# Hand-synchronised five-engine pipeline for an adaLN block: gated linear scan, then an eight-expert thresholded MoE

A Trainium2 kernel in raw Bass, reviewed for correctness before it was run.

## The reference

~~~python
import numpy as np
import jax
import jax.numpy as jnp
def _softmax(x, axis=-1):
    return jax.nn.softmax(x, axis=axis)
def _gelu(x):
    return jax.nn.gelu(x, approximate=True)
def _silu(x):
    return jax.nn.silu(x)
def _sigmoid(x):
    return jax.nn.sigmoid(x)
def _layernorm(x, axis=-1, eps=1e-05):
    m = jnp.mean(x, axis=axis, keepdims=True)
    v = jnp.var(x, axis=axis, keepdims=True)
    return (x - m) / jnp.sqrt(v + eps)
def _scatter_add(tgt, idx, src, axis=0):
    return tgt.at[idx].add(src)
def _segment_sum(src, seg, n):
    return jax.ops.segment_sum(src, seg, n)
kernel_name = 'mk_adaln_d1_jaxref_r8_0735a8'
def setup_inputs(seed: int=0):
    np.random.seed(seed)
    _w = jnp.asarray
    def _L0_attn_setup():
        import jax, jax.numpy as jnp
        import numpy as np
        B, T, D = (4, 512, 128)
        def _ssm(v, A, C):
            decay = jax.nn.sigmoid(A)
            vT = jnp.swapaxes(v, 0, 1)
            def step(h, vt):
                h = decay * h + vt
                return (h, h)
            h0 = jnp.zeros(vT.shape[1:], dtype=v.dtype)
            _, hs = jax.lax.scan(step, h0, vT)
            return jnp.swapaxes(hs, 0, 1) * C
        key = jax.random.key(seed)
        ks = jax.random.split(key, 7)
        s_in = 1.0 / np.sqrt(D)
        return {'x': jax.random.normal(ks[0], (B, T, D), dtype=jnp.float32), 'W_in': jax.random.uniform(ks[1], (D, 2 * D), jnp.float32, -s_in, s_in), 'b_in': jax.random.uniform(ks[2], (2 * D,), jnp.float32, -s_in, s_in), 'A': jax.random.normal(ks[3], (D,), dtype=jnp.float32), 'C': jax.random.normal(ks[4], (D,), dtype=jnp.float32), 'W_out': jax.random.uniform(ks[5], (D, D), jnp.float32, -s_in, s_in), 'b_out': jax.random.uniform(ks[6], (D,), jnp.float32, -s_in, s_in)}
    _L0_attn_in = _L0_attn_setup()
    def _L0_ffn_setup():
        import jax, jax.numpy as jnp
        import numpy as np
        THRESHOLD = 0.1
        key = jax.random.key(seed)
        k1, k2, k3 = jax.random.split(key, 3)
        B, S, D, E = (4, 512, 128, 8)
        inputs = jax.random.normal(k1, (B, S, D), dtype=jnp.float32)
        gate_w = jax.random.normal(k2, (D, E), dtype=jnp.float32) * 0.02
        gate_b = jnp.zeros((E,), dtype=jnp.float32)
        expert_w = jax.random.normal(k3, (E, D, D), dtype=jnp.float32) * 0.02
        expert_b = jnp.zeros((E, D), dtype=jnp.float32)
        return {'inputs': inputs, 'gate_w': gate_w, 'gate_b': gate_b, 'expert_w': expert_w, 'expert_b': expert_b}
    _L0_ffn_in = _L0_ffn_setup()
    _L0_c = _w((lambda *s: np.random.randn(*s).astype(np.float32) * 0.05)(8, 128))
    _L0_wmod = _w((lambda *s: np.random.randn(*s).astype(np.float32) * 0.05)(128, 6 * 128) * 128 ** (-0.5))
    _d = {'L0_attn_x': _L0_attn_in['x'], 'L0_attn_W_in': _L0_attn_in['W_in'], 'L0_attn_b_in': _L0_attn_in['b_in'], 'L0_attn_A': _L0_attn_in['A'], 'L0_attn_C': _L0_attn_in['C'], 'L0_attn_W_out': _L0_attn_in['W_out'], 'L0_attn_b_out': _L0_attn_in['b_out'], 'L0_ffn_gate_w': _L0_ffn_in['gate_w'], 'L0_ffn_gate_b': _L0_ffn_in['gate_b'], 'L0_ffn_expert_w': _L0_ffn_in['expert_w'], 'L0_ffn_expert_b': _L0_ffn_in['expert_b'], 'L0_c': _L0_c, 'L0_wmod': _L0_wmod}
    _x0 = _d['L0_attn_x']
    _d['L0_attn_x'] = jax.random.normal(jax.random.fold_in(jax.random.key(seed), 1), (8, 1024, 128), dtype=_x0.dtype)
    del _x0
    return _d
def reference(L0_attn_x, L0_attn_W_in, L0_attn_b_in, L0_attn_A, L0_attn_C, L0_attn_W_out, L0_attn_b_out, L0_ffn_gate_w, L0_ffn_gate_b, L0_ffn_expert_w, L0_ffn_expert_b, L0_c, L0_wmod):
    def _L0_attn_ref(x, W_in, b_in, A, C, W_out, b_out):
        import jax, jax.numpy as jnp
        import numpy as np
        B, T, D = (4, 512, 128)
        def _ssm(v, A, C):
            decay = jax.nn.sigmoid(A)
            vT = jnp.swapaxes(v, 0, 1)
            def step(h, vt):
                h = decay * h + vt
                return (h, h)
            h0 = jnp.zeros(vT.shape[1:], dtype=v.dtype)
            _, hs = jax.lax.scan(step, h0, vT)
            return jnp.swapaxes(hs, 0, 1) * C
        proj = x @ W_in + b_in
        v, gate = jnp.split(proj, 2, axis=-1)
        gate = jax.nn.sigmoid(gate)
        y = gate * _ssm(v, A, C)
        return y @ W_out + b_out
    def _L0_ffn_ref(inputs, gate_w, gate_b, expert_w, expert_b):
        import jax, jax.numpy as jnp
        import numpy as np
        THRESHOLD = 0.1
        d = inputs.shape[-1]
        x = inputs.reshape(-1, d)
        gate_logits = jax.nn.softmax(x @ gate_w + gate_b, axis=-1)
        selected = (gate_logits >= THRESHOLD).astype(x.dtype)
        weights = gate_logits * selected
        wsum = jnp.sum(weights, axis=-1, keepdims=True)
        weights = weights / jnp.where(wsum == 0, jnp.ones_like(wsum), wsum)
        E = expert_w.shape[0]
        out = jnp.zeros((x.shape[0], expert_w.shape[-1]), dtype=x.dtype)
        for e in range(E):
            out = out + weights[:, e:e + 1] * (x @ expert_w[e] + expert_b[e])
        return out.reshape(*inputs.shape[:-1], out.shape[-1])
    x = L0_attn_x
    mod = (_silu(L0_c) @ L0_wmod).reshape(L0_c.shape[0], 6, 1, -1)
    sa, ca, ga, sb, cb, gb = (mod[:, 0], mod[:, 1], mod[:, 2], mod[:, 3], mod[:, 4], mod[:, 5])
    ga = (2 * (ga >= 0) - 1) * jnp.maximum(jnp.abs(ga), 0.25)
    gb = (2 * (gb >= 0) - 1) * jnp.maximum(jnp.abs(gb), 0.25)
    h = _layernorm(x, axis=-1) * (1 + ca) + sa
    x = x + ga * _L0_attn_ref(h, L0_attn_W_in, L0_attn_b_in, L0_attn_A, L0_attn_C, L0_attn_W_out, L0_attn_b_out)
    h = _layernorm(x, axis=-1) * (1 + cb) + sb
    x = x + gb * _L0_ffn_ref(h, L0_ffn_gate_w, L0_ffn_gate_b, L0_ffn_expert_w, L0_ffn_expert_b)
    return x
_drawn_inputs = setup_inputs
def setup_inputs(seed=0):
    import zlib
    import numpy as np
    out = dict(_drawn_inputs(seed))
    spreads = {'L0_ffn_gate_b': (0.0, 0.8), 'L0_ffn_expert_b': (0.0, 0.777)}
    factors = {'L0_attn_b_in': 3.692, 'L0_attn_b_out': 4.289, 'L0_ffn_gate_w': 4.616}
    for name, (base, spread) in spreads.items():
        noise = np.random.default_rng([zlib.crc32(name.encode()), seed]).standard_normal(out[name].shape)
        drawn = base * np.exp(spread * noise) if base else spread * noise
        out[name] = jnp.asarray(drawn.astype(out[name].dtype))
    for name, factor in factors.items():
        out[name] = (out[name] * factor).astype(out[name].dtype)
    return out
~~~

## The kernel

A first version; none has passed the check yet.

The kernel computes the whole block over 16 groups of 512 tokens, software-pipelined so that one step runs the scan layer of group s+2, the router of group s+1 and the experts of group s. Twelve middle steps run as a three-trip hardware loop of four; the rest are unrolled. C and the attention output gate `ga` are folded into weights. Expert products use float32r high/low splits, broadcast biases use three-way bf16 splits, and every dependency is a counted semaphore.

~~~python
from contextlib import ExitStack
import concourse.bass as bass
from concourse import mybir
F32 = mybir.dt.float32
F32R = mybir.dt.float32r
BF16 = mybir.dt.bfloat16
I32 = mybir.dt.int32
ALU = mybir.AluOpType
ACT = mybir.ActivationFunctionType
AX = mybir.AxisListType
P = 128
TILES = 4
GROUP = TILES * P
LN_EPS = 1e-5
THRESHOLD = 0.1
GATE_FLOOR = 0.25
RSQRT_SEED = float(0x5F3759DF)
SLOTS = 4
RING = 4
HALVES = 8
DVE_HALF = 7
PART = 32
def adaln_kernel(nc, x_d, w_in_d, b_in_d, a_d, c_skip_d, w_out_d, b_out_d, gate_w_d, gate_b_d,
                 expert_w_d, expert_b_d, cond_d, wmod_d, out_d):
    batches, seq, d = x_d.shape
    experts = gate_w_d.shape[1]
    groups = batches * seq // GROUP
    per_batch = seq // GROUP
    assert d == P and experts == 8 and per_batch == 2 and groups % SLOTS == 0
    TE = TILES * experts
    first_looped, looped = 1, groups - SLOTS
    x_g = x_d.rearrange("b t d -> (b t) d").rearrange("(g j p) d -> g p j d", j=TILES, p=P)
    out_g = out_d.rearrange("b t d -> (b t) d").rearrange("(g j p) d -> g p j d", j=TILES, p=P)
    with ExitStack() as ctx:
        def sb(name, shape, dt=F32):
            return ctx.enter_context(nc.sbuf_tensor(name, shape, dt))
        def bank(name):
            return ctx.enter_context(nc.psum_tensor(name, [P, 512], F32))
        def sem(name):
            return ctx.enter_context(nc.semaphore(name))
        ident = sb("ident", [P, P])
        w_in = sb("w_in", [P, 2 * P])
        wmod = sb("wmod", [P, 6 * P])
        w_out = sb("w_out", [P, P])
        w_outc = sb("w_outc", [P, P])
        w_outg = sb("w_outg", [P, batches, P])
        gate_w = sb("gate_w", [P, experts])
        gate_b = sb("gate_b", [P, experts])
        expert_w = sb("expert_w", [P, experts * P])
        expert_w_hi = sb("expert_w_hi", [P, experts * P], F32R)
        expert_w_lo = sb("expert_w_lo", [P, experts * P], F32R)
        expert_b = sb("expert_b", [3 * TE, TILES * P])
        expert_b_parts = sb("expert_b_parts", [3 * TE, TILES * P], F32R)
        cond = sb("cond", [batches, P])
        cond_tanh = sb("cond_tanh", [batches, P])
        cond_silu2 = sb("cond_silu2", [batches, P])
        silu_t = sb("silu_t", [P, batches])
        mod_cols = sb("mod_cols", [P, 4, batches])
        a_col = sb("a_col", [P, 1])
        c_col = sb("c_col", [P, 1])
        c_half = sb("c_half", [P, 1])
        b_gate = sb("b_gate", [P, 1])
        b_gate_half = sb("b_gate_half", [P, 1])
        decay = sb("decay", [P, 1])
        a_tanh = sb("a_tanh", [P, 1])
        b_v_row = sb("b_v_row", [1, P])
        b_out_row = sb("b_out_row", [batches, P])
        res_row = sb("res_row", [1, P])
        res_rows = sb("res_rows", [batches, P])
        res_row_mid = sb("res_row_mid", [1, P])
        res_rows_mid = sb("res_rows_mid", [batches, P])
        b_v_parts = sb("b_v_parts", [3 * PART, P], BF16)
        ones_bf = sb("ones_bf", [3 * PART, GROUP], BF16)
        gab_parts = sb("gab_parts", [3 * PART, P], BF16)
        pick_bf = sb("pick_bf", [3 * PART, batches, P], BF16)
        pick = sb("pick", [batches, batches, P])
        g_abs = sb("g_abs", [batches, 2 * P])
        g_sign = sb("g_sign", [batches, 2 * P])
        g_rows = sb("g_rows", [batches, 2 * P])
        gb_all = sb("gb_all", [P, batches, P])
        x_in = sb("x_in", [P, SLOTS, GROUP])
        x1 = sb("x1", [P, SLOTS, GROUP])
        xn1 = sb("xn1", [P, 2, GROUP])
        xn2 = sb("xn2", [P, 2, GROUP])
        h1_t = sb("h1_t", [P, 2, GROUP])
        h2_t = sb("h2_t", [P, 2, GROUP])
        h2_hi = sb("h2_hi", [P, 2, GROUP], F32R)
        h2_lo = sb("h2_lo", [P, 2, GROUP], F32R)
        hs = sb("hs", [P, 2, GROUP])
        gate_th = sb("gate_th", [P, 2, GROUP])
        y_t = sb("y_t", [P, 2, GROUP])
        bn1 = sb("bn1", [P, TILES, 6])
        bn2 = sb("bn2", [P, TILES, 6])
        mean_var = sb("mean_var", [P, 2 * TILES, 2])
        var_e = sb("var_e", [P, 2 * TILES])
        half_bits = sb("half_bits", [P, 2 * TILES], I32)
        guess = sb("guess", [P, 2 * TILES])
        guess_t = sb("guess_t", [P, 2 * TILES])
        rstd = sb("rstd", [P, 2, 2 * TILES])
        neg_mean = sb("neg_mean", [P, 2, 2 * TILES])
        logit = sb("logit", [P, TILES, experts])
        l_max = sb("l_max", [P, TILES])
        l_sub = sb("l_sub", [P, TILES, experts])
        l_exp = sb("l_exp", [P, TILES, experts])
        l_sum = sb("l_sum", [P, TILES])
        keep = sb("keep", [P, TILES, experts])
        w_sum = sb("w_sum", [P, TILES])
        w_inv = sb("w_inv", [P, TILES])
        w_kept = sb("w_kept", [P, TILES, experts])
        wts = sb("wts", [P, 2, TILES, experts])
        w_parts = sb("w_parts", [P, 3, TE], F32R)
        w_parts_t = sb("w_parts_t", [3 * TE, 2, P], F32R)
        z = sb("z", [P, 2, TILES, experts, P])
        mix = sb("mix", [P, 2, TILES, P])
        mix_g = sb("mix_g", [P, 2, TILES, P])
        ring = [bank(f"ring{r}") for r in range(RING)]
        bank_a = bank("bank_a")
        bank_b = bank("bank_b")
        bank_v = bank("bank_v")
        bank_g = bank("bank_g")
        cond_in = sem("cond_in")
        early_in = sem("early_in")
        late_in = sem("late_in")
        bias_in = sem("bias_in")
        zeroed = sem("zeroed")
        ident_zero = sem("ident_zero")
        ident_ready = sem("ident_ready")
        lo_ready = sem("lo_ready")
        tanh_ready = sem("tanh_ready")
        silu_ready = sem("silu_ready")
        hi_ready = sem("hi_ready")
        gb_ready = sem("gb_ready")
        picks_ready = sem("picks_ready")
        silu2_ready = sem("silu2_ready")
        mod_ready = sem("mod_ready")
        guarded = sem("guarded")
        v_bias_ready = sem("v_bias_ready")
        outw_ready = sem("outw_ready")
        bias_parts_ready = sem("bias_parts_ready")
        prep_step = sem("prep_step")
        silu_t_done = sem("silu_t_done")
        mod_done = sem("mod_done")
        ga_done = sem("ga_done")
        gb_done = sem("gb_done")
        x_loaded = sem("x_loaded")
        x_ready = sem("x_ready")
        bn_done = sem("bn_done")
        stats_done = sem("stats_done")
        root_step = sem("root_step")
        rstd_ready = sem("rstd_ready")
        xn1_ready = sem("xn1_ready")
        xn2_ready = sem("xn2_ready")
        xt_ready = sem("xt_ready")
        h1_ready = sem("h1_ready")
        v_ready = sem("v_ready")
        g_ready = sem("g_ready")
        scan_done = sem("scan_done")
        gate_done = sem("gate_done")
        y_ready = sem("y_ready")
        o_ready = sem("o_ready")
        x1_ready = sem("x1_ready")
        x1t_ready = sem("x1t_ready")
        h2_ready = sem("h2_ready")
        h2_split = sem("h2_split")
        logit_ready = sem("logit_ready")
        logit_read = sem("logit_read")
        router_step = sem("router_step")
        sub_ready = sem("sub_ready")
        exp_ready = sem("exp_ready")
        w_ready = sem("w_ready")
        wp_ready = sem("wp_ready")
        wt_ready = sem("wt_ready")
        wt_copied = sem("wt_copied")
        bias_ready = sem("bias_ready")
        e_ready = [sem(f"e_ready{r}") for r in range(RING)]
        e_used = [sem(f"e_used{r}") for r in range(RING)]
        pair_added = sem("pair_added")
        chain_step = sem("chain_step")
        mix_step = sem("mix_step")
        mix_ready = sem("mix_ready")
        mixg_ready = sem("mixg_ready")
        out_ready = sem("out_ready")
        out_sent = sem("out_sent")
        block = ctx.enter_context(nc.Block())
        def steps(eng, step, first, last):
            for s in range(first, first_looped):
                step(s, 0)
            with eng.Fori(0, looped // SLOTS) as i:
                for s in range(first_looped, first_looped + SLOTS):
                    step(s, i)
            for s in range(first_looped + looped, last + 1):
                step(s, 0)
        def wait_apart(eng, *waits):
            waits = [(semaphore, v if isinstance(v, int) else eng.snap(v)) for semaphore, v in waits]
            eng.wait_ge(ident_ready, 1)
            for semaphore, value in waits:
                eng.wait_ge(semaphore, value)
        def tile(buf, slot, j):
            return buf[:, slot, j * P:(j + 1) * P]
        def by_tile(ap):
            return ap.rearrange("p (j n) -> p j n", j=TILES)
        def slot_of(buf, g):
            if isinstance(g, int):
                return by_tile(buf[:, g % SLOTS, :])
            return buf[:, bass.ds(g % SLOTS, 1), :].rearrange("p s (j n) -> p (s j) n", j=TILES)
        @block.sync
        def _(sp):
            def arrived(g):
                sp.wait_ge(x_loaded, 16 * (g + 1))
                sp.sem_inc(x_ready, 1)
            def load(g):
                sp.dma_start(slot_of(x_in, g), x_g[g]).then_inc(x_loaded, 16)
            def refill(g):
                arrived(g + SLOTS - 1)
                wait_apart(sp, (x1_ready, g + 1))
                sp.dma_start(slot_of(x_in, g), x_g[g + SLOTS]).then_inc(x_loaded, 16)
            def store(g):
                wait_apart(sp, (out_ready, g + 1), (out_sent, 16 * g))
                sp.dma_start(out_g[g], slot_of(x1, g)).then_inc(out_sent, 16)
            load(0)
            sp.dma_start(cond[:, :], cond_d).then_inc(cond_in, 16)
            sp.dma_start(wmod[:, :], wmod_d).then_inc(cond_in, 16)
            sp.dma_start(w_in[:, :], w_in_d).then_inc(early_in, 16)
            for g in range(1, SLOTS):
                arrived(g - 1)
                load(g)
            head = 3
            for g in range(head):
                refill(g)
            with sp.Fori(0, groups - SLOTS - head) as g:
                store(g)
                refill(g + head)
            arrived(groups - 1)
            sp.sem_inc(x_ready, 1)
            with sp.Fori(groups - SLOTS - head, groups) as g:
                store(g)
            sp.wait_ge(out_sent, 16 * groups)
        @block.gpsimd
        def _(pool):
            nc.gpsimd.memset(ident[:, :], 0.0).then_inc(ident_zero, 1)
            nc.gpsimd.memset(expert_b[:, :], 0.0).then_inc(zeroed, 1)
            pool.wait_ge(ident_zero, 1)
            nc.gpsimd.affine_select(out=ident[:, :], in_=ident[:, :], compare_op=ALU.not_equal,
                                    fill=1.0, base=0, pattern=[[-1, P]],
                                    channel_multiplier=1).then_inc(ident_ready, 1)
            nc.gpsimd.memset(b_v_parts[:, :], 0.0)
            nc.gpsimd.memset(gab_parts[:, :], 0.0)
            nc.gpsimd.memset(ones_bf[:, :], 1.0)
            nc.gpsimd.memset(pick_bf[:, :, :], 0.0).then_inc(zeroed, 1)
            def norm(src, slot_src, dst, pair, col):
                for j in range(TILES):
                    last = nc.gpsimd.tensor_scalar(
                        tile(dst, pair % 2, j), tile(src, slot_src, j),
                        neg_mean[:, pair % 2, col + j:col + j + 1],
                        rstd[:, pair % 2, col + j:col + j + 1], ALU.add, ALU.mult)
                return last
            def step(s, i):
                q = SLOTS * i
                g1, g0, gt = s + 1, s, s - 1
                if g1 < groups:
                    pool.wait_ge(rstd_ready, g1 + 3 + q)
                if 0 <= g1 < groups:
                    if g1 >= 2:
                        wait_apart(pool, (x1t_ready, g1 - 1 + q))
                    norm(x1, g1 % SLOTS, xn2, g1, 0).then_inc(xn2_ready, 1)
                if 0 <= gt < groups:
                    wait_apart(pool, (mix_ready, gt + 1 + q))
                    if gt == 0:
                        pool.wait_ge(gb_ready, 1)
                    b = gt // per_batch + (SLOTS // per_batch) * i
                    nc.gpsimd.tensor_tensor(
                        mix_g[:, gt % 2], mix[:, gt % 2],
                        gb_all[:, bass.ds(b, 1), :].to_broadcast([P, TILES, P]),
                        ALU.mult).then_inc(mixg_ready, 1)
                if 0 <= g1 + 2 < groups:
                    if g1 >= 0:
                        wait_apart(pool, (xt_ready, g1 + 1 + q))
                    norm(x_in, (g1 + 2) % SLOTS, xn1, g1, TILES).then_inc(xn1_ready, 1)
                if 0 <= g0 < groups:
                    zs = z[:, g0 % 2]
                    for t in range(3):
                        for k in (2 * t, 2 * t + 1):
                            pool.wait_ge(e_used[k % RING], 2 * g0 + k // RING + 1 + 2 * q)
                        nc.gpsimd.tensor_tensor(zs[:, t, 0:4, :], zs[:, t, 0:4, :], zs[:, t, 4:8, :],
                                                ALU.add).then_inc(pair_added, 1)
                        if t == 1:
                            pool.wait_ge(pair_added, 4 * g0 + 2 + 4 * q)
                            nc.gpsimd.tensor_tensor(zs[:, 0:2, 0:2, :], zs[:, 0:2, 0:2, :],
                                                    zs[:, 0:2, 2:4, :], ALU.add).then_inc(pair_added, 1)
                if s == -3:
                    pool.wait_ge(hi_ready, 1)
                    nc.gpsimd.tensor_tensor(expert_w_lo[:, :], expert_w[:, :],
                                            expert_w_hi[:, :].bitcast(F32),
                                            ALU.subtract).then_inc(lo_ready, 1)
            steps(pool, step, -3, groups)
        @block.scalar
        def _(act):
            def column(v):
                return v.rearrange("(p o) -> p o", o=1)
            def row(v):
                return v.rearrange("(o n) -> o n", o=1)
            act.dma_start(a_col[:, :], column(a_d)).then_inc(early_in, 16)
            act.dma_start(b_gate[:, :], column(b_in_d[P:2 * P])).then_inc(early_in, 16)
            act.dma_start(c_col[:, :], column(c_skip_d)).then_inc(early_in, 16)
            act.dma_start(b_v_row[:, :], row(b_in_d[0:P])).then_inc(early_in, 16)
            act.dma_start(b_out_row[:, :], row(b_out_d).to_broadcast([batches, P])).then_inc(early_in, 16)
            act.dma_start(w_out[:, :], w_out_d).then_inc(late_in, 16)
            act.dma_start(gate_w[:, :], gate_w_d).then_inc(late_in, 16)
            act.dma_start(gate_b[:, :], row(gate_b_d).to_broadcast([P, experts])).then_inc(late_in, 16)
            for h in range(2):
                act.dma_start(
                    expert_w[:, h * 512:(h + 1) * 512].rearrange("p (e n) -> p e n", e=4),
                    expert_w_d[4 * h:4 * h + 4].rearrange("e d n -> d e n")).then_inc(late_in, 16)
            act.wait_ge(cond_in, 32)
            act.wait_ge(early_in, 16 * 6)
            nc.scalar.activation(cond_tanh[:, :], cond[:, :], ACT.Tanh, scale=0.5)
            nc.scalar.activation(a_tanh[:, :], a_col[:, :], ACT.Tanh, scale=0.5)
            nc.scalar.mul(b_gate_half[:, :], b_gate[:, :], 0.5)
            nc.scalar.mul(c_half[:, :], c_col[:, :], 0.5).then_inc(tanh_ready, 1)
            act.wait_ge(silu_t_done, 1)
            nc.scalar.mul(silu_t[:, :], bank_a[:, 0:batches], 0.5).then_inc(silu_ready, 1)
            act.wait_ge(zeroed, 1)
            for part in range(3):
                for t in range(TILES):
                    r = part * TE + t * experts
                    act.dma_start(expert_b[r:r + experts, t * P:(t + 1) * P], expert_b_d).then_inc(bias_in, 16)
            def late_prep():
                act.wait_ge(late_in, 16 * 5)
                nc.scalar.copy(expert_w_hi[:, :], expert_w[:, :]).then_inc(hi_ready, 1)
                act.wait_ge(bias_in, 16 * 3 * TILES)
                nc.scalar.copy(expert_b_parts[:, :], expert_b[:, :]).then_inc(hi_ready, 1)
                act.wait_ge(gb_done, 1)
                for h in range(2):
                    last = nc.scalar.copy(gb_all[:, 4 * h:4 * h + 4, :],
                                          ring[2 + h][:, :].rearrange("p (b n) -> p b n", b=4))
                last.then_inc(gb_ready, 1)
            def mod(k, b):
                return mod_cols[:, k, bass.ds(b, 1)]
            def weigh(g0, k, q):
                r, t, h = k % RING, k // 2, k % 2
                act.wait_ge(e_ready[r], 2 * g0 + k // RING + 1 + 2 * q)
                for e in range(4 * h, 4 * h + 4):
                    last = nc.scalar.activation(
                        z[:, g0 % 2, t, e, :], ring[r][:, (e % 4) * P:(e % 4 + 1) * P], ACT.Copy,
                        scale=wts[:, g0 % 2, t, e:e + 1])
                last.then_inc(e_used[r], 1)
            def step(s, i):
                q = SLOTS * i
                g2, g1, g0 = s + 2, s + 1, s
                bq = (SLOTS // per_batch) * i
                A, B, E = 0 <= g2 < groups, 0 <= g1 < groups, 0 <= g0 < groups
                if E:
                    act.wait_ge(wt_ready, g0 + 1 + q)
                    if g0 >= 1:
                        act.wait_ge(bias_ready, g0 - 1 + q)
                    nc.scalar.copy(w_parts_t[:, g0 % 2, :], bank_g[0:3 * TE, 0:P]).then_inc(wt_copied, 1)
                if A:
                    if g2 == 0:
                        act.wait_ge(mod_ready, 1)
                    if g2 >= 2:
                        wait_apart(act, (xt_ready, g2 + 1 + q), (g_ready, g2 - 1 + q))
                    else:
                        act.wait_ge(xt_ready, g2 + 1)
                    b = g2 // per_batch + bq
                    nc.scalar.activation(h1_t[:, g2 % 2, :], bank_a[:, :], ACT.Identity,
                                         bias=mod(0, b), scale=mod(1, b)).then_inc(h1_ready, 1)
                if s == -2:
                    late_prep()
                if E:
                    act.wait_ge(w_ready, g0 + 1 + q)
                    if g0 >= 1:
                        act.wait_ge(mix_ready, g0 - 1 + q)
                    weigh(g0, 0, q)
                if B:
                    if g1 >= 2:
                        wait_apart(act, (x1t_ready, g1 + 1 + q), (h2_split, g1 - 1 + q),
                                   (e_ready[RING - 1], 2 * g1 - 2 + 2 * q))
                    else:
                        act.wait_ge(x1t_ready, g1 + 1)
                    b = g1 // per_batch + bq
                    nc.scalar.activation(h2_hi[:, g1 % 2, :], bank_b[:, :], ACT.Identity,
                                         bias=mod(2, b), scale=mod(3, b))
                    nc.scalar.activation(h2_t[:, g1 % 2, :], bank_b[:, :], ACT.Identity,
                                         bias=mod(2, b), scale=mod(3, b)).then_inc(h2_ready, 1)
                if E:
                    weigh(g0, 1, q)
                if A:
                    act.wait_ge(g_ready, g2 + 1 + q)
                    if g2 >= 2:
                        act.wait_ge(y_ready, g2 - 1 + q)
                    nc.scalar.activation(gate_th[:, g2 % 2, :], bank_g[:, :], ACT.Tanh,
                                         bias=b_gate_half[:, 0:1], scale=0.5).then_inc(gate_done, 1)
                if E:
                    weigh(g0, 2, q)
                if B:
                    act.wait_ge(sub_ready, g1 + 1 + q)
                    nc.scalar.activation(l_exp[:, :, :], l_sub[:, :, :], ACT.Exp).then_inc(exp_ready, 1)
                if E:
                    for k in range(3, DVE_HALF):
                        weigh(g0, k, q)
            steps(act, step, -2, groups - 1)
        @block.vector
        def _(dve):
            vec = nc.vector
            made = [0]
            def prep(ins):
                made[0] += 1
                ins.then_inc(prep_step, 1)
                dve.wait_ge(prep_step, made[0])
            def split_rows(src, rest, mid, dst, n):
                prep(vec.tensor_copy(dst[0:n, :], src))
                prep(vec.tensor_tensor(rest, src, dst[0:n, :], ALU.subtract))
                prep(vec.tensor_copy(dst[PART:PART + n, :], rest))
                prep(vec.tensor_copy(mid, dst[PART:PART + n, :]))
                prep(vec.tensor_tensor(rest, rest, mid, ALU.subtract))
                return vec.tensor_copy(dst[2 * PART:2 * PART + n, :], rest)
            def picks():
                one_hot = ident[0:batches, 0:batches].unsqueeze(2).to_broadcast([batches, batches, P])
                dve.wait_ge(ident_ready, 1)
                vec.tensor_copy(pick[:, :, :], one_hot)
                dve.wait_ge(zeroed, 2)
                for part in range(3):
                    last = vec.tensor_copy(pick_bf[PART * part:PART * part + batches, :, :], one_hot)
                last.then_inc(picks_ready, 1)
            def modulation():
                dve.wait_ge(mod_done, 1)
                for k, plus in ((0, 0.0), (1, 1.0), (2, 0.0), (3, 1.0)):
                    last = vec.tensor_scalar(mod_cols[:, k, :], bank_b[:, k * batches:(k + 1) * batches],
                                             plus, None, ALU.add)
                last.then_inc(mod_ready, 1)
                dve.wait_ge(mod_done, 2)
                rows = bank_v[0:batches, 0:2 * P]
                prep(vec.tensor_scalar(g_sign[:, :], rows, 0.0, 2.0, ALU.is_ge, ALU.mult))
                prep(vec.tensor_scalar(g_sign[:, :], g_sign[:, :], -1.0, None, ALU.add))
                prep(vec.tensor_tensor(g_abs[:, :], g_sign[:, :], rows, ALU.mult))
                vec.scalar_tensor_tensor(out=g_rows[:, :], in0=g_abs[:, :], scalar=GATE_FLOOR,
                                         in1=g_sign[:, :], op0=ALU.max, op1=ALU.mult).then_inc(guarded, 1)
            def v_bias():
                prep(vec.tensor_scalar(decay[:, :], a_tanh[:, :], 0.5, 0.5, ALU.mult, ALU.add))
                split_rows(b_v_row[:, :], res_row[:, :], res_row_mid[:, :], b_v_parts, 1) \
                    .then_inc(v_bias_ready, 1)
            def out_weights():
                dve.wait_ge(late_in, 16 * 5)
                prep(vec.tensor_scalar(w_outc[:, :], w_out[:, :], c_half[:, 0:1], None, ALU.mult))
                dve.wait_ge(ga_done, 1)
                for h in range(2):
                    vec.tensor_tensor(w_outg[:, 4 * h:4 * h + 4, :],
                                      ring[h][:, :].rearrange("p (b n) -> p b n", b=4),
                                      w_outc[:, :].unsqueeze(1).to_broadcast([P, 4, P]), ALU.mult)
                prep(vec.tensor_tensor(res_rows[:, :], g_rows[:, 0:P], b_out_row[:, :], ALU.mult))
                split_rows(res_rows[:, :], res_rows[:, :], res_rows_mid[:, :], gab_parts, batches) \
                    .then_inc(outw_ready, 1)
            def bias_parts():
                dve.wait_ge(hi_ready, 2)
                low = slice(2 * TE, 3 * TE)
                vec.tensor_tensor(expert_b_parts[low, :], expert_b[low, :],
                                  expert_b_parts[low, :].bitcast(F32), ALU.subtract) \
                    .then_inc(bias_parts_ready, 1)
            def stats(buf, g, bn, j):
                return vec.bn_stats(bn[:, j, :], tile(buf, g % SLOTS, j))
            ROOT = 11
            def root(n, pair, q):
                par = pair % 2
                if n:
                    dve.wait_ge(root_step, ROOT * (pair + 2) + n + ROOT * q)
                else:
                    dve.wait_ge(stats_done, pair + 3 + q)
                if n == 0:
                    vec.tensor_scalar(neg_mean[:, par, :], mean_var[:, :, 0], -1.0, None, ALU.mult)
                    ins = vec.tensor_scalar(var_e[:, :], mean_var[:, :, 1], LN_EPS, None, ALU.add)
                elif n == 1:
                    ins = vec.tensor_scalar(half_bits[:, :], var_e[:, :].bitcast(I32), 1, None,
                                            ALU.logical_shift_right)
                elif n == 2:
                    ins = vec.tensor_scalar(guess[:, :].bitcast(I32), half_bits[:, :], -1.0, RSQRT_SEED,
                                            ALU.mult, ALU.add)
                elif n % 3 == 0:
                    ins = vec.scalar_tensor_tensor(out=guess_t[:, :], in0=guess[:, :], scalar=-0.5,
                                                   in1=guess[:, :], op0=ALU.mult, op1=ALU.mult)
                elif n % 3 == 1:
                    ins = vec.tensor_tensor(guess_t[:, :], guess_t[:, :], var_e[:, :], ALU.mult)
                else:
                    dst = rstd[:, par, :] if n == ROOT else guess[:, :]
                    ins = vec.scalar_tensor_tensor(out=dst, in0=guess_t[:, :], scalar=1.5,
                                                   in1=guess[:, :], op0=ALU.add, op1=ALU.mult)
                ins.then_inc(rstd_ready if n == ROOT else root_step, 1)
            ROUTER = 7
            def router(n, g, q):
                def before(k):
                    dve.wait_ge(router_step, ROUTER * g + k + ROUTER * q)
                spread = [P, TILES, experts]
                if n == 0:
                    dve.wait_ge(logit_ready, g + 1 + q)
                    vec.tensor_tensor(logit[:, :, :],
                                      bank_v[:, 0:TE].rearrange("p (j e) -> p j e", j=TILES),
                                      gate_b[:, :].unsqueeze(1).to_broadcast(spread),
                                      ALU.add).then_inc(logit_read, 1)
                elif n == 1:
                    dve.wait_ge(logit_read, g + 1 + q)
                    vec.tensor_reduce(l_max[:, :], logit[:, :, :], AX.X, ALU.max).then_inc(router_step, 1)
                elif n == 2:
                    before(1)
                    vec.tensor_tensor(l_sub[:, :, :], logit[:, :, :],
                                      l_max[:, :].unsqueeze(2).to_broadcast(spread),
                                      ALU.subtract).then_inc(sub_ready, 1)
                elif n == 3:
                    dve.wait_ge(exp_ready, g + 1 + q)
                    vec.tensor_reduce(l_sum[:, :], l_exp[:, :, :], AX.X, ALU.add).then_inc(router_step, 1)
                elif n == 4:
                    before(2)
                    vec.scalar_tensor_tensor(out=keep[:, :, :], in0=l_sum[:, :].unsqueeze(2).to_broadcast(spread),
                                             scalar=THRESHOLD, in1=l_exp[:, :, :],
                                             op0=ALU.mult, op1=ALU.is_le).then_inc(router_step, 1)
                elif n == 5:
                    before(3)
                    vec.tensor_tensor(w_kept[:, :, :], keep[:, :, :], l_exp[:, :, :],
                                      ALU.mult).then_inc(router_step, 1)
                elif n == 6:
                    before(4)
                    vec.tensor_reduce(w_sum[:, :], w_kept[:, :, :], AX.X, ALU.add).then_inc(router_step, 1)
                elif n == 7:
                    before(5)
                    vec.reciprocal(w_inv[:, :], w_sum[:, :]).then_inc(router_step, 1)
                elif n == 8:
                    before(6)
                    if g >= 2:
                        dve.wait_ge(e_used[2], 2 * g - 2 + 2 * q)
                    vec.tensor_tensor(wts[:, g % 2], w_kept[:, :, :],
                                      w_inv[:, :].unsqueeze(2).to_broadcast(spread),
                                      ALU.mult).then_inc(w_ready, 1)
                elif n == 9:
                    dve.wait_ge(w_ready, g + 1 + q)
                    if g >= 1:
                        dve.wait_ge(wt_ready, g + q)
                    vec.tensor_copy(w_parts[:, 0:3:2, :],
                                    wts[:, g % 2].rearrange("p j e -> p (j e)").unsqueeze(1)
                                    .to_broadcast([P, 2, TE])).then_inc(router_step, 1)
                else:
                    before(7)
                    vec.tensor_tensor(w_parts[:, 1, :], wts[:, g % 2].rearrange("p j e -> p (j e)"),
                                      w_parts[:, 0, :].bitcast(F32), ALU.subtract).then_inc(wp_ready, 1)
            def chain(n, g, q):
                if n == 0:
                    dve.wait_ge(e_ready[3], 2 * g + 2 + 2 * q)
                    dve.wait_ge(e_used[2], 2 * g + 2 + 2 * q)
                else:
                    dve.wait_ge(chain_step, 3 * g + n + 3 * q)
                ins = vec.scalar_tensor_tensor(
                    out=z[:, g % 2, 3, 0, :], in0=ring[3][:, n * P:(n + 1) * P],
                    scalar=wts[:, g % 2, 3, 4 + n:5 + n], in1=z[:, g % 2, 3, 0, :],
                    op0=ALU.mult, op1=ALU.add)
                ins.then_inc(e_used[3] if n == 3 else chain_step, 1)
            def step(s, i):
                q = SLOTS * i
                g2, g1, g0, gt = s + 2, s + 1, s, s - 1
                A, B, E = 0 <= g2 < groups, 0 <= g1 < groups, 0 <= g0 < groups
                looping = first_looped <= s < first_looped + SLOTS
                next_norm = 0 <= g2 + 2 < groups
                if A:
                    if g2 == 0:
                        v_bias()
                    dve.wait_ge(v_ready, g2 + 1 + q)
                    if g2 % per_batch:
                        dve.wait_ge(scan_done, g2 + q)
                    vec.tensor_tensor_scan(
                        hs[:, g2 % 2, :], decay[:, 0:1].to_broadcast([P, GROUP]), bank_v[:, :],
                        hs[:, (g2 - 1) % 2, GROUP - 1:GROUP] if g2 % per_batch else 0.0,
                        ALU.mult, ALU.add).then_inc(scan_done, 1)
                if B:
                    dve.wait_ge(h2_ready, g1 + 1 + q)
                    vec.tensor_tensor(h2_lo[:, g1 % 2, :], h2_t[:, g1 % 2, :],
                                      h2_hi[:, g1 % 2, :].bitcast(F32),
                                      ALU.subtract).then_inc(h2_split, 1)
                if 0 <= gt < groups:
                    dve.wait_ge(mixg_ready, gt + 1 + q)
                    vec.tensor_tensor(x1[:, gt % SLOTS, :],
                                      mix_g[:, gt % 2].rearrange("p j n -> p (j n)"),
                                      x1[:, gt % SLOTS, :], ALU.add).then_inc(out_ready, 1)
                if A:
                    dve.wait_ge(scan_done, g2 + 1 + q)
                    dve.wait_ge(gate_done, g2 + 1 + q)
                    vec.scalar_tensor_tensor(out=y_t[:, g2 % 2, :], in0=gate_th[:, g2 % 2, :], scalar=1.0,
                                             in1=hs[:, g2 % 2, :], op0=ALU.add,
                                             op1=ALU.mult).then_inc(y_ready, 1)
                if g2 == 0:
                    out_weights()
                if g1 == 0:
                    bias_parts()
                if next_norm:
                    dve.wait_ge(x_ready, g2 + 3 + q)
                for n in range(11):
                    if B:
                        router(n, g1, q)
                    if next_norm and n in (1, 2, 4, 6):
                        stats(x_in, g2 + 2, bn1, (1, 2, 4, 6).index(n))
                if A:
                    dve.wait_ge(o_ready, g2 + 1 + q)
                    if g2 >= 3:
                        dve.wait_ge(out_sent, 16 * (g2 - 3) + 16 * q)
                    vec.tensor_tensor(x1[:, g2 % SLOTS, :], bank_a[:, :], x_in[:, g2 % SLOTS, :],
                                      ALU.add).then_inc(x1_ready, 1)
                    dve.wait_ge(x1_ready, g2 + 1 + q)
                if A or next_norm:
                    if A:
                        for j in range(TILES):
                            last = stats(x1, g2, bn2, j)
                    else:
                        last = stats(x_in, g2 + 2, bn1, TILES - 1)
                    last.then_inc(bn_done, 1)
                    wait_apart(dve, (bn_done, g2 + 3 + q))
                    for j in range(TILES):
                        if A:
                            last = vec.bn_aggr(mean_var[:, j, :], bn2[:, j, :])
                        if next_norm:
                            last = vec.bn_aggr(mean_var[:, TILES + j, :], bn1[:, j, :])
                    last.then_inc(stats_done, 1)
                for n in range(ROOT + 1):
                    if A or next_norm:
                        root(n, g2, q)
                    if E and n < 4:
                        chain(n, g0, q)
                    if E and n == 4:
                        dve.wait_ge(pair_added, 4 * g0 + 3 + 4 * q)
                        vec.tensor_tensor(mix[:, g0 % 2, 0:2, :], z[:, g0 % 2, 0:2, 0, :],
                                          z[:, g0 % 2, 0:2, 1, :], ALU.add)
                    if E and n == 6:
                        dve.wait_ge(pair_added, 4 * g0 + 4 + 4 * q)
                        dve.wait_ge(e_used[3], 2 * g0 + 2 + 2 * q)
                        vec.tensor_reduce(mix[:, g0 % 2, 2:4, :],
                                          z[:, g0 % 2, 2:4, 0:4, :].rearrange("p t e n -> p t n e"),
                                          AX.X, ALU.add).then_inc(mix_step, 1)
                if E:
                    dve.wait_ge(bias_ready, g0 + 1 + q)
                    dve.wait_ge(mix_step, g0 + 1 + q)
                    vec.tensor_tensor(mix[:, g0 % 2], mix[:, g0 % 2], by_tile(bank_b[:, :]),
                                      ALU.add).then_inc(mix_ready, 1)
            vec.memset(mean_var[:, :, :], 1.0)
            picks()
            dve.wait_ge(tanh_ready, 1)
            vec.scalar_tensor_tensor(out=cond_silu2[:, :], in0=cond_tanh[:, :], scalar=1.0,
                                     in1=cond[:, :], op0=ALU.add, op1=ALU.mult).then_inc(silu2_ready, 1)
            step(-4, 0)
            modulation()
            steps(dve, step, -3, groups)
        @block.tensor
        def _(pe):
            mm = nc.tensor.matmul
            pe.wait_ge(ident_ready, 1)
            pe.wait_ge(silu2_ready, 1)
            nc.tensor.transpose(bank_a[:, 0:batches], cond_silu2[:, :],
                                ident[0:batches, 0:batches]).then_inc(silu_t_done, 1)
            pe.wait_ge(silu_ready, 1)
            pe.wait_ge(cond_in, 32)
            for k, section in enumerate((0, 1, 3, 4)):
                last = mm(bank_b[:, k * batches:(k + 1) * batches],
                          wmod[:, section * P:(section + 1) * P], silu_t[:, :], start=True, stop=True)
            last.then_inc(mod_done, 1)
            for k, section in enumerate((2, 5)):
                last = mm(bank_v[0:batches, k * P:(k + 1) * P], silu_t[:, :],
                          wmod[:, section * P:(section + 1) * P], start=True, stop=True)
            last.then_inc(mod_done, 1)
            def gate_rows():
                pe.wait_ge(picks_ready, 1)
                pe.wait_ge(guarded, 1)
                for k, done in ((0, ga_done), (1, gb_done)):
                    for b in range(batches):
                        last = mm(ring[2 * k + b // 4][:, (b % 4) * P:(b % 4 + 1) * P], pick[:, b, :],
                                  g_rows[:, k * P:(k + 1) * P], start=True, stop=True)
                    last.then_inc(done, 1)
            def turn(bank_x, src, par, done):
                for j in range(TILES):
                    last = nc.tensor.transpose(bank_x[:, j * P:(j + 1) * P], tile(src, par, j), ident[:, :])
                last.then_inc(done, 1)
            def half(k, g0, q):
                r, t, h = k % RING, k // 2, k % 2
                if g0 >= 1 or k >= RING:
                    pe.wait_ge(e_used[r], 2 * g0 + k // RING + 2 * q)
                cols = slice(4 * h * P, (4 * h + 4) * P)
                hi, lo = tile(h2_hi, g0 % 2, t), tile(h2_lo, g0 % 2, t)
                mm(ring[r][:, :], hi, expert_w_hi[:, cols], start=True, stop=False)
                mm(ring[r][:, :], hi, expert_w_lo[:, cols], start=False, stop=False)
                mm(ring[r][:, :], lo, expert_w_hi[:, cols], start=False, stop=True).then_inc(e_ready[r], 1)
            def step(s, i):
                q = SLOTS * i
                g2, g1, g0 = s + 2, s + 1, s
                bq = (SLOTS // per_batch) * i
                A, B, E = 0 <= g2 < groups, 0 <= g1 < groups, 0 <= g0 < groups
                if A:
                    pe.wait_ge(xn1_ready, g2 + 1 + q)
                    if g2 >= 1:
                        pe.wait_ge(x1_ready, g2 + q)
                    turn(bank_a, xn1, g2 % 2, xt_ready)
                if s == -2:
                    gate_rows()
                if s == 0:
                    pe.wait_ge(lo_ready, 1)
                    pe.wait_ge(outw_ready, 1)
                    pe.wait_ge(gb_ready, 1)
                if E:
                    pe.wait_ge(h2_split, g0 + 1 + q)
                    half(0, g0, q)
                    half(1, g0, q)
                if B:
                    pe.wait_ge(xn2_ready, g1 + 1 + q)
                    if g0 >= 1:
                        pe.wait_ge(mix_ready, g0 + q)
                    turn(bank_b, xn2, g1 % 2, x1t_ready)
                if A:
                    pe.wait_ge(h1_ready, g2 + 1 + q)
                    if g2 == 0:
                        pe.wait_ge(early_in, 16 * 6)
                        pe.wait_ge(v_bias_ready, 1)
                    if g0 >= 0:
                        pe.wait_ge(logit_read, g0 + 1 + q)
                    mm(bank_v[:, :], b_v_parts[:, :], ones_bf[:, :], start=True, stop=False)
                    mm(bank_v[:, :], w_in[:, 0:P], h1_t[:, g2 % 2, :], start=False,
                       stop=True).then_inc(v_ready, 1)
                    if g0 >= 0:
                        pe.wait_ge(wt_copied, g0 + 1 + q)
                    mm(bank_g[:, :], w_in[:, P:2 * P], h1_t[:, g2 % 2, :], start=True,
                       stop=True).then_inc(g_ready, 1)
                if E:
                    half(2, g0, q)
                if B:
                    pe.wait_ge(h2_ready, g1 + 1 + q)
                    if A:
                        pe.wait_ge(scan_done, g2 + 1 + q)
                    else:
                        pe.wait_ge(logit_read, g1)
                    for j in range(TILES):
                        last = mm(bank_v[:, j * experts:(j + 1) * experts], tile(h2_t, g1 % 2, j),
                                  gate_w[:, :], start=True, stop=True)
                    last.then_inc(logit_ready, 1)
                if E:
                    half(3, g0, q)
                    pe.wait_ge(wt_copied, g0 + 1 + q)
                    if s == 0:
                        pe.wait_ge(bias_parts_ready, 1)
                    if not B:
                        pe.wait_ge(mix_ready, g0)
                    mm(bank_b[:, :], w_parts_t[:, g0 % 2, :], expert_b_parts[:, :], start=True,
                       stop=True).then_inc(bias_ready, 1)
                if A:
                    pe.wait_ge(y_ready, g2 + 1 + q)
                    if g2 == 0:
                        pe.wait_ge(outw_ready, 1)
                    b = g2 // per_batch + bq
                    mm(bank_a[:, :], pick_bf[:, bass.ds(b, 1), :].rearrange("p b n -> p (b n)"),
                       gab_parts[:, :].unsqueeze(1).to_broadcast([3 * PART, TILES, P]),
                       start=True, stop=False)
                    for j in range(TILES):
                        last = mm(bank_a[:, j * P:(j + 1) * P], tile(y_t, g2 % 2, j),
                                  w_outg[:, bass.ds(b, 1), :].rearrange("p b n -> p (b n)"),
                                  start=False, stop=(j == TILES - 1))
                    last.then_inc(o_ready, 1)
                if E:
                    for k in range(4, HALVES):
                        half(k, g0, q)
                if B:
                    pe.wait_ge(wp_ready, g1 + 1 + q)
                    if A:
                        pe.wait_ge(gate_done, g2 + 1 + q)
                    else:
                        pe.wait_ge(wt_copied, g1)
                    nc.tensor.transpose(bank_g[0:3 * TE, 0:P],
                                        w_parts[:, :, :].bitcast(F32).rearrange("p a b -> p (a b)"),
                                        ident[:, :]).then_inc(wt_ready, 1)
            steps(pe, step, -2, groups - 1)
_INS = ["L0_attn_x", "L0_attn_W_in", "L0_attn_b_in", "L0_attn_A", "L0_attn_C", "L0_attn_W_out",
        "L0_attn_b_out", "L0_ffn_gate_w", "L0_ffn_gate_b", "L0_ffn_expert_w", "L0_ffn_expert_b",
        "L0_c", "L0_wmod"]
_OUTS = [((8, 1024, 128), "float32")]
def kernel(**inputs):
    import numpy as _np
    import concourse.bacc as _bacc
    from concourse import mybir as _mybir
    from concourse.bass_utils import run_bass_kernel_spmd as _run
    nc = _bacc.Bacc("TRN2", target_bir_lowering=False, num_devices=1)
    arrays, args = {}, []
    for name in _INS:
        a = _np.ascontiguousarray(inputs[name])
        arrays[f"in_{name}_dram"] = a
        args.append(nc.dram_tensor(f"in_{name}_dram", a.shape, _mybir.dt.from_np(a.dtype), kind="ExternalInput").ap())
    for i, (shape, dtype) in enumerate(_OUTS):
        dt = _mybir.dt.from_np(_np.dtype(dtype))
        args.append(nc.dram_tensor(f"out_{i}_dram", shape, dt, kind="ExternalOutput").ap())
    adaln_kernel(nc, *args)
    r = _run(nc, [arrays], core_ids=[0])
    return r.results[0]["out_0_dram"]
~~~

## The check

The check is the build for the chip, then a run in the instruction-level simulator with its race detector on. The run must end, and the outputs must be finite and agree with the reference within bounds. The ways it can end:

A. it passes
B. a data race: two accesses to the same memory (SBUF, PSUM or DRAM) that nothing orders, a PSUM bank conflict among them
C. a semaphore race: a wait that different increments can meet, or an increment or clear that is not ordered with a wait and can change what the wait sees
D. deadlock or hang: instructions wait on each other for ever, whether the build finds the cycle, the simulator stops, or the run times out
E. NaN or inf turns up in an output or on the way
F. wrong values: finite, but they differ from the reference by more than the check allows
G. a read of memory that was never written or still holds another tile's data, or an access out of bounds
H. the build refuses the kernel: no space, an operand or instruction that the hardware rules do not allow, or a check of the builder such as low-precision accumulation
I. the chip stops the program with an error

## The review, before the run

**Loop edges.** `steps` unrolls up to s=0, loops s=1..4 with q=0,4,8 (real s 1..12), then unrolls from 13.
- Parities, `% SLOTS` and batch indices survive because q is a multiple of 4. Post-loop batch indices are plain integers.
- `next_norm` is decided at build time, so at real s=12 the DVE takes statistics of a nonexistent group 16. It waits for `x_ready` 6+3+8=17. SP supplies 16 arrivals plus the extra `sp.sem_inc(x_ready, 1)`.
- That read hits slot 0, which holds group 12 and has no later writer. Pool never uses the result, since its last `g1 + 2` is 15.

**DMA semaphores.**
- `arrived(g-1)` precedes `load(g)`, and each store waits for `out_sent` 16*g. Each of these semaphores therefore has one transfer in flight.
- `x1` reuse waits for 16*(g2-3), which covers store g2-4.
- `early_in` 96, `cond_in` 32, `late_in` 80 and `bias_in` 192 are all full totals.

**PSUM, eight banks.**
- bank_a: transpose, h1, output matmul, x1 add; ordered by `xt_ready`, `h1_ready`, `o_ready`, `x1_ready`.
- bank_b: transpose, two h2 reads, bias matmul, mix; ordered by `x1t_ready`, `h2_ready`, `bias_ready`, `mix_ready`.
- bank_v alternates v and logits through `scan_done` and `logit_read`. bank_g alternates gate and weight transpose through `gate_done` and `wt_copied`.
- Ring 3 has two consumers, ACT (k=3) and DVE (k=7). Half 7 waits for `e_used[3]` 2g+1 and the next half 3 for 2g+2, so the two increments cannot swap.
- Setup use of the rings is closed by `outw_ready` and `gb_ready` before the first half.

**SBUF reuse.**
- z: ACT waits for `mix_ready` g0-1.
- h2 buffers: ACT waits for `h2_split` g1-1 and `e_ready[3]` 2(g1-2)+2.
- wts: `e_used[2]` 2(g-2)+2 is ACT's k=6, its last read; the DVE chain is covered by the DVE's own wait for `e_used[3]` 2(g-2)+2.
- rstd and neg_mean: `v_ready` follows `xn1_ready` g2+1, hence Pool's last norm of pair g2-2.
- w_parts waits for `wt_ready` g, and w_parts_t for `bias_ready` g0-1.

**Counts.** Root makes 11 `root_step` increments per pair, router 7, chain 3, and `pair_added` 4, with the combined add third. Every wait matches.

**Deadlock.** Within a step, weigh(3) needs exp, which needs the logits, which need h2, which needs only weigh(0). Half 7 and chain come after these. Store(g) needs a result from step g+1, and refill(g+3) needs x1 from that same step. No cycle found.

**Same-engine read after write.** DVE waits on its own semaphore in `prep`, root, router, chain, stats and mix. `g_rows` is covered through `ga_done`.

**Initialisation.** `mean_var` is set to 1.0 before pairs -2 and -1. The padded rows of `b_v_parts`, `gab_parts`, `pick_bf` and `expert_b` are zeroed first.

**Numerics.**
- The integer seed loses low bits in fp32, but three Newton rounds recover it.
- The largest of eight softmax values is at least 0.125, so `w_sum` cannot be zero.
- Logits stay in full fp32, so threshold flips are unlikely. The dropped lo*lo product is negligible.

**Doubtful places.**
- bank_a opens with a bf16 matmul over the whole bank, then adds four column blocks with `start=False`, closing only on the last. The written bits are set across the bank, so the additions are right (the Trainium skill's "PSUM — Partial Sum Buffer").
- When A is false, `last = stats(x_in, g2 + 2, bn1, TILES - 1)` rewrites bn1[3] straight after its first write. It is the same engine and the same value, and the DVE queue is FIFO.
- Register-held offsets used as activation `bias` and `scale`, and the 3-D broadcast moving operand against a 2-D output, depend on the builder accepting them.

Least trusted: those dynamic operands, `mod_cols[:, k, bass.ds(b, 1)]` as bias and scale.

SBUF totals roughly 140 KiB per partition, so space is fine.

Chances: A 0.64, B 0.08, C 0.03, D 0.03, E 0.01, F 0.06, G 0.02, H 0.12, I 0.01.

Forecast: A.

## The result

The version failed with a data race.

~~~text
RaceCondition: Single-core race (core 0)
WRITE(bn1) without proper synchronization with prior op WRITE(bn1) which is DVE instruction #10, but this WRITE is only synchronized with DVE instructions through #0.
Prior Instruction I-1044 : DVE BNStats out=[dt.float32@bn1_set+18:[[24, 128], [1, 6]]] in=[dt.float32@x_in_set+384:[[2048, 128], [1, 128]]] 
Current Instruction I-1045 : DVE BNStats out=[dt.float32@bn1_set+18:[[24, 128], [1, 6]]] in=[dt.float32@x_in_set+384:[[2048, 128], [1, 128]]]  update:S[bn_done]++1
~~~

## The repair

A later version passed the same check. Against the failing version:

~~~diff
--- before.py
+++ after.py
@@ -191,7 +191,7 @@
             for s in range(first_looped + looped, last + 1):
                 step(s, 0)
         def wait_apart(eng, *waits):
-            waits = [(semaphore, v if isinstance(v, int) else eng.snap(v)) for semaphore, v in waits]
+            waits = [(semaphore, v if isinstance(v, int) else eng.to_reg(v)) for semaphore, v in waits]
             eng.wait_ge(ident_ready, 1)
             for semaphore, value in waits:
                 eng.wait_ge(semaphore, value)
@@ -257,11 +257,12 @@
             def step(s, i):
                 q = SLOTS * i
                 g1, g0, gt = s + 1, s, s - 1
-                if g1 < groups:
-                    pool.wait_ge(rstd_ready, g1 + 3 + q)
+                if g1 >= 2:
+                    if g1 < groups:
+                        wait_apart(pool, (rstd_ready, g1 + 3 + q), (x1t_ready, g1 - 1 + q))
+                else:
+                    pool.wait_ge(rstd_ready, g1 + 3)
                 if 0 <= g1 < groups:
-                    if g1 >= 2:
-                        wait_apart(pool, (x1t_ready, g1 - 1 + q))
                     norm(x1, g1 % SLOTS, xn2, g1, 0).then_inc(xn2_ready, 1)
                 if 0 <= gt < groups:
                     wait_apart(pool, (mix_ready, gt + 1 + q))
@@ -592,7 +593,7 @@
                     if B:
                         router(n, g1, q)
                     if next_norm and n in (1, 2, 4, 6):
-                        stats(x_in, g2 + 2, bn1, (1, 2, 4, 6).index(n))
+                        last = stats(x_in, g2 + 2, bn1, (1, 2, 4, 6).index(n))
                 if A:
                     dve.wait_ge(o_ready, g2 + 1 + q)
                     if g2 >= 3:
@@ -604,8 +605,6 @@
                     if A:
                         for j in range(TILES):
                             last = stats(x1, g2, bn2, j)
-                    else:
-                        last = stats(x_in, g2 + 2, bn1, TILES - 1)
                     last.then_inc(bn_done, 1)
                     wait_apart(dve, (bn_done, g2 + 3 + q))
                     for j in range(TILES):
~~~

## Which parts matter

Each of these was run through the same check:

- only the part of the repair at lines 194 to 194 (from `waits = [(semaphore, v if isinstance(v, int) else eng.snap(v)) for sem`) of the failing version: failed with a data race, as before
- only the part of the repair at lines 260 to 264 (from `if g1 < groups:`) of the failing version: failed with a data race, as before
- only the part of the repair at lines 595 to 595 (from `stats(x_in, g2 + 2, bn1, (1, 2, 4, 6).index(n))`) of the failing version: failed with a data race, as before
- the repair without its part at lines 194 to 194 (from `waits = [(semaphore, v if isinstance(v, int) else eng.snap(v)) for sem`) of the failing version: passed the check
- the repair without its part at lines 260 to 264 (from `if g1 < groups:`) of the failing version: passed the check
- the repair without its part at lines 607 to 608 (from `else:`) of the failing version: failed with a data race, as before

## Why

**The lines.** In the DVE `step`, the layer-norm statistics for `x_in` are made inside the router loop:

`if next_norm and n in (1, 2, 4, 6):` / `stats(x_in, g2 + 2, bn1, (1, 2, 4, 6).index(n))`

The four values of n give tiles 0, 1, 2, 3, so all four columns of `bn1` are written there. Later, when A is false, the code issues tile 3 a second time so as to have an instruction that carries the increment:

`else:` / `last = stats(x_in, g2 + 2, bn1, TILES - 1)`

**When it happens.** A needs `0 <= g2`, while `next_norm` needs only `0 <= g2 + 2`. With g2 = s + 2, A is false and `next_norm` true at s = -4 and s = -3 only. The message names the first of these. Its output offset 18 is 3 * 6, tile 3 of `bn1`. Its input offset 384 is 3 * 128 in slot 0; at s = -3 the slot would be 1 and the offset 512 + 384.

**Why nothing orders the two writes.** At s = -4, B is false, so n = 7 to 10 emit no router work. E and A are false too. The second `stats` therefore follows the first with no wait between them.

The count agrees with the message. The DVE's instructions in order are the `mean_var` memset (1), the `pick` copy (2), three `pick_bf` copies (3 to 5), the `cond_silu2` operation (6) and four `stats` (7 to 10). The prior write is #10.

Up to there the DVE has waited only on `ident_ready`, `zeroed`, `tanh_ready` and `x_ready`. Pool, ACT and SP raise these, and none of the increments waited for depends on DVE work. That is "synchronized with DVE instructions through #0". The detector does not take issue order on the DVE as ordering between two writes of the same bytes.

The wait on `bn_done` comes after the second write. It orders `bn_aggr` behind the writes but cannot order one write behind the other.

**What the repair does.** Two parts belong together. Deleting the `else` branch removes the second write. Changing the loop line to `last = stats(...)` hands `bn_done` to the real fourth statistic. With A false, `last` would otherwise be unbound at `last.then_inc(bn_done, 1)`; the deletion without the new assignment was not run. With A true, the `bn2` loop overwrites `last`, so those steps are unchanged. Each step with A or `next_norm` true still adds one to `bn_done`, so the wait value `g2 + 3 + q` still fits. This is a cure: the unordered pair no longer exists.

**What the runs decide.** The repair without the deletion failed as before, so this repair needs the deletion. The `last =` line alone failed as before, because the second write is still there.

The change from `eng.snap(v)` to `eng.to_reg(v)` failed alone, and the repair passed without it. The same holds for the regrouped Pool waits on `rstd_ready` and `x1t_ready`. Neither has anything to do with this failure.

**Not settled.** The repair without both unrelated parts at once was not run, though each was shown to be unnecessary singly. Only one report is printed, so the same duplicate at s = -3 was not reported on its own, but the code repeats it there.

## On a chip

Probably only the checker objects: both instructions run on the same engine, read the same unchanged bytes of `x_in` and write the same values to the same place, and `bn_aggr` waits for `bn_done` from the second one. This rests on the code; the Trainium skill's "VectorE: DVE Perf Modes" reports measured stale same-engine reads after writes but no measurement of a write after a write, and nothing was run on a chip.

## The review in hindsight

The review found the exact line and then dismissed it: "rewrites bn1[3] straight after its first write. It is the same engine and the same value, and the DVE queue is FIFO." It assumed, without checking, that queue order counts as ordering and that equal values make the overlap acceptable. The check includes a race detector, which here asked for synchronization between the two writes and was not satisfied by equal values.

The earlier line "Same-engine read after write. DVE waits on its own semaphore" audited only reads that follow writes. A write after a write on one engine was not on that list.

The code gave enough to see it. At s = -4 no `dve.wait_ge` stands between the n = 6 statistic and the `else` branch, and no wait before it depends on any DVE instruction. The kernel elsewhere follows dependent DVE steps with a wait on a DVE semaphore, as `prep` does, which is a sign that queue order was not relied upon.

The least trust went to the register-held bias and scale operands. The repair keeps them unchanged and passes, so the builder accepts them. Race was given 0.08.

## What to carry to other kernels

On the DVE, list write-after-write pairs as well as read-after-write pairs, and look between the two for an explicit drain or a wait on an increment that the first one's completion must precede; FIFO order and equal values did not satisfy the race detector here. Expand the prologue and epilogue trips of a software pipeline separately: guards that differ, such as A against `next_norm`, can issue an operation twice with no wait between. When a compute engine's increment needs a carrier, attach it to the real last instruction instead of repeating one.
